# A change to a kernel

A Trainium2 kernel in Tile for eight cores. Each change is traced through the code before it is run; then its result is given, and at the end why.

## The inputs

From the reference program:

~~~python
kernel_name = 'mk_audio_tower_d1_tok_audfeat512_r4_936d05'
~~~

The reference program's inputs, by name, type and shape, before any split over the cores:

~~~text
x: bfloat16 [64, 32, 250]
L0_tok_W_ve: bfloat16 [128, 32]
L0_tok_b_ve: bfloat16 [128]
L0_tok_W_lin: bfloat16 [128, 128]
L0_tok_b_lin: bfloat16 [128]
L0_attn_w_qkv: bfloat16 [384, 128]
L0_attn_w_out: bfloat16 [128, 128]
L0_attn_b_out: bfloat16 [128]
L0_ffn_attn_w: bfloat16 [128, 1]
L0_ffn_attn_b: bfloat16 [1]
L0_ffn_gate_w: bfloat16 [128, 8]
L0_ffn_gate_b: bfloat16 [8]
L0_ffn_w1: bfloat16 [8, 128, 512]
L0_ffn_b1: bfloat16 [8, 512]
L0_ffn_w2: bfloat16 [8, 512, 128]
L0_ffn_b2: bfloat16 [8, 128]
~~~

## The kernel

This version passes the check below.

~~~python
import math
from contextlib import ExitStack
import numpy as np
import ml_dtypes
import concourse.bass as bass
import concourse.tile as tile
from concourse import mybir
from concourse.libnrt import (
    PhysicalAddress,
    get_dma_mask_from_physical,
    logical_to_physical_core_id,
)
F32 = mybir.dt.float32
BF = mybir.dt.bfloat16
U32 = mybir.dt.uint32
ACTF = mybir.ActivationFunctionType
ALU = mybir.AluOpType
AX = mybir.AxisListType
T = 250
HT = 125
D = 128
NB = 8
NH = 8
NE = 8
ALPHA = 0.1
DECAY = -math.log(0.9)
EPS = 1e-5
LIMIT = 64.0
def input_shard_spec():
    return {"x": (("core_a", "core_b", "hbm"), None, None)}
def _smoothing():
    a = np.zeros((T, T))
    a[0, 0] = 1.0
    for t in range(1, T):
        a[t] = (1 - ALPHA) * a[t - 1]
        a[t, t] += ALPHA
    m = 0.5 * (a + a[::-1, ::-1])
    d = np.zeros((T, T))
    for t in range(1, T):
        d[t, t] = 1.0
        d[t, t - 1] = -1.0
    return m @ d
def _consts():
    p = np.arange(128)
    eye = np.eye(128)
    cen = eye - 1.0 / 128
    mdt = _smoothing().T
    md = np.zeros((128, 2, T))
    md[:HT] = mdt.reshape(2, HT, T).transpose(1, 0, 2)
    diag = np.zeros((128, HT))
    k = np.arange(HT)
    diag[:HT] = np.exp(DECAY * np.maximum(k[:, None] - k[None, :], 0))
    q = np.arange(T)
    fq = np.zeros((128, T))
    fk = np.zeros((128, T))
    for j in range(4):
        r = 32 * j + 16
        fq[r] = 1.0
        fk[r] = np.where(q < HT, -q, 0)
        fq[r + 1] = (q >= HT)
        fk[r + 1] = np.where(q >= HT, -q, 0)
        fq[r + 2] = np.where(q < HT, -q, 0)
        fk[r + 2] = (q >= HT)
        fk[r + 3] = 1.0
    row0 = np.zeros((128, T))
    row0[0] = 1.0
    oc = np.full((128, 2), 1.0 / 128)
    dadd = np.zeros((128, HT))
    dadd[:HT] = np.maximum(k[:, None] - k[None, :], 0)
    bm = (p[:, None] // 32 == p[None, :] // 32).astype(float)
    a = np.concatenate([eye, cen, md.reshape(128, 2 * T)], axis=1)
    b = np.concatenate([diag, p[:, None], fq, fk, row0, oc, dadd, np.zeros((128, 1)), bm], axis=1)
    return a.astype(ml_dtypes.bfloat16), b.astype(ml_dtypes.bfloat16)
def op(engine, dur, alloc=None, wait=(), sets=(), free=(), lag=0.0):
    return {engine: dur} if dur else engine, alloc, wait, sets, free, lag
class Scheduler:
    LAT = 0.2
    SELF = 0.13
    WINDOW = 0.05
    def __init__(self, slots):
        self.busy = {e: 0.0 for e in ("PE", "ACT", "DVE", "POOL", "SP")}
        self.events, self.tasks = {}, []
        self.slots = {s: (0.0, None) for s in slots}
        self.slot, self.slot_of, self.turn = None, {}, 0
    def take(self, kind, fallback):
        if self.slot is not None and self.slot[0] in kind:
            return self.slot
        self.turn += 1
        return fallback[self.turn % len(fallback)]
    def add(self, prio, gen):
        self._next([prio, len(self.tasks), gen, None, (0.0, None)])
    def _next(self, task):
        try:
            task[3] = next(task[2])
            if task not in self.tasks:
                self.tasks.append(task)
        except StopIteration:
            if task in self.tasks:
                self.tasks.remove(task)
    def _after(self, point, engine):
        t, e = point
        return t if e is None else t + (self.SELF if e == engine and e != "PE" else 0.0 if e == engine else self.LAT)
    def _start(self, task, engine, _):
        _, alloc, wait, _, _, _ = task[3]
        t = max(self.busy[engine], self._after(task[4], engine))
        for w in wait:
            if w not in self.events:
                return None
            t = max(t, self._after(self.events[w], engine))
        slot = None
        if alloc is not None:
            free = [(self._after(v, engine), k) for k, v in self.slots.items() if k[0] in alloc and v is not None]
            if not free:
                return None
            f, slot = min(free)
            t = max(t, f)
        return t, slot
    def run(self):
        while self.tasks:
            ready = []
            for task in self.tasks:
                for option in task[3][0].items():
                    st = self._start(task, *option)
                    if st is not None:
                        ready.append((st[0] + option[1], st[0], task, st[1], option))
            best = {}
            for r in ready:
                if id(r[2]) not in best or r[0] < best[id(r[2])][0]:
                    best[id(r[2])] = r
            ready = list(best.values())
            first = min(ready, key=lambda r: r[1])
            engine = first[4][0]
            _, t, task, slot, (engine, dur) = min(
                (r for r in ready if r[4][0] == engine and r[1] <= first[1] + self.WINDOW),
                key=lambda r: (r[2][0], r[1]),
            )
            _, _, _, sets, free, lag = task[3]
            self.engine = engine
            end = t + dur
            self.busy[engine] = end
            for name in sets:
                self.events[name] = (end + lag, engine)
            task[4] = (end, engine)
            if slot is not None:
                self.slots[slot] = None
            self.slot = slot
            self._next(task)
            self.slot = None
            for tl in free:
                self.slots[self.slot_of.pop(tl())] = (end, engine)
            yield
def kernel(tc, ins, outs):
    nc = tc.nc
    PE, DVE, ACT, POOL, SP = nc.tensor, nc.vector, nc.scalar, nc.gpsimd, nc.sync
    out = outs[0]
    ca_np, cb_np = _consts()
    ca_d = nc.inline_tensor(ca_np, name="const_a")
    cb_d = nc.inline_tensor(cb_np, name="const_b")
    with ExitStack() as st:
        cp = st.enter_context(tc.sbuf_pool(name="consts", bufs=1))
        wk = st.enter_context(tc.sbuf_pool(name="work", bufs=2))
        ps_sc = st.enter_context(tc.psum_pool(name="ps_sc", bufs=1))
        ps_o = st.enter_context(tc.psum_pool(name="ps_o", bufs=1))
        ps_m = st.enter_context(tc.psum_pool(name="ps_m", bufs=1))
        sch = Scheduler([("sc", 0), ("sc", 1), ("po", 0), ("m", 0), ("m", 1), ("m", 2)])
        psum_of = [("m", i) for i in range(3)]
        pools = {"sc": ps_sc, "po": ps_o, "m": ps_m}
        def mt(shape, dt, name, kinds=("m",)):
            slot = sch.take(kinds, psum_of)
            tl = pools[slot[0]].tile(shape, dt, name=name, tag="%s%d" % slot)
            sch.slot_of[name_of(tl)] = slot
            return tl
        def name_of(tl):
            return id(tl)
        def rel(tl):
            return lambda: name_of(tl)
        nc.scalar.preload_act_table_set("exp_and_others")
        x_sb = cp.tile([128, 2, T], BF, name="x_sb")
        SP.dma_start(out=x_sb[:], in_=ins["x"][:, :, :].rearrange("(g b) c t -> (b c) g t", g=2))
        ca = cp.tile([128, 256 + 2 * T], BF, name="ca")
        ACT.dma_start(out=ca[:], in_=ca_d[:, :])
        ident = ca[:, 0:128]
        cen = ca[:, 128:256]
        mdt = ca[:, 256:].rearrange("p (c t) -> p c t", c=2)
        wlin = cp.tile([128, 128], BF, name="wlin")
        ACT.dma_start(out=wlin[:], in_=ins["L0_tok_W_lin"][:, :])
        wve = cp.tile([128, 32], BF, name="wve")
        ACT.dma_start(out=wve[:], in_=ins["L0_tok_W_ve"][:, :])
        wqkv = cp.tile([128, 3, 128], BF, name="wqkv")
        SP.dma_start(out=wqkv[:], in_=ins["L0_attn_w_qkv"][:, :].rearrange("(i o) h -> o i h", i=3))
        cb = cp.tile([128, 126 + 3 * T + 2 + HT + 1 + 128], BF, name="cb")
        SP.dma_start(out=cb[:], in_=cb_d[:, :])
        ediag = cb[0:HT, 0:HT]
        fq = cb[:, 126:126 + T]
        fk = cb[:, 126 + T:126 + 2 * T]
        row0 = cb[:, 126 + 2 * T:126 + 3 * T]
        dadd = cb[0:HT, 126 + 3 * T + 2:126 + 3 * T + 2 + HT]
        bmask = cb[:, 126 + 3 * T + 3 + HT:]
        onec = cb[:, 126 + 3 * T:126 + 3 * T + 1]
        bcol = cp.tile([128, 3], BF, name="bcol")
        for i, nm in enumerate(["L0_tok_b_ve", "L0_tok_b_lin", "L0_attn_b_out"]):
            SP.dma_start(out=bcol[:, i:i + 1], in_=ins[nm][:].rearrange("(p o) -> p o", o=1))
        wout = cp.tile([128, 128], BF, name="wout")
        SP.dma_start(out=wout[:], in_=ins["L0_attn_w_out"][:, :])
        aw = cp.tile([128, 1], BF, name="aw")
        SP.dma_start(out=aw[:], in_=ins["L0_ffn_attn_w"][:, :])
        gw_b = cp.tile([128, NE], BF, name="gw_b")
        SP.dma_start(out=gw_b[:], in_=ins["L0_ffn_gate_w"][:, :])
        gb_b = cp.tile([128, NE], BF, name="gb_b")
        SP.dma_start(
            out=gb_b[:],
            in_=ins["L0_ffn_gate_b"][:].rearrange("(o e) -> o e", o=1).to_broadcast([128, NE]),
        )
        w2p = cp.tile([128, 4, 256], BF, name="w2p")
        POOL.memset(w2p[:], 0.0)
        wq_p = cp.tile([128, 8, 32], BF, name="wq_p")
        POOL.memset(wq_p[:], 0.0)
        wk_p = cp.tile([128, 8, 32], BF, name="wk_p")
        POOL.memset(wk_p[:], 0.0)
        brow = cp.tile([HT, 256], BF, name="brow")
        NQ = 4
        qpads, vaugs = [], []
        for i in range(NQ):
            qp = cp.tile([128, 2, 2, T], BF, name=f"qpad{i}")
            (POOL if i == 0 else DVE).memset(qp[:], 0.0)
            qpads.append(qp)
            va = cp.tile([HT, 2, NH, 17], BF, name=f"vaug{i}")
            POOL.memset(va[:, :, :, 16:17], 1.0)
            vaugs.append(va)
        gls = [cp.tile([HT, 2, 2, 9], BF, name=f"gl{i}") for i in range(4)]
        for gl in gls:
            POOL.memset(gl[:], 1.0)
        mhalf = cp.tile([HT, 4], F32, name="mhalf")
        POOL.memset(mhalf[:], -0.5)
        b1p = cp.tile([128, 512], BF, name="b1p")
        DVE.memset(b1p[:], 0.0)
        b2p = cp.tile([128, 128], BF, name="b2p")
        DVE.memset(b2p[:], 0.0)
        SP.dma_start(out=b1p[0:NE, :], in_=ins["L0_ffn_b1"][:, :])
        SP.dma_start(out=b2p[0:NE, :], in_=ins["L0_ffn_b2"][:, :])
        NH_BUF = 3
        hbufs = []
        for i in range(NH_BUF):
            hb = cp.tile([128, 4, 256], BF, name=f"hbuf{i}")
            POOL.memset(hb[:, :, T:256], 0.0)
            hbufs.append(hb)
        fqb = cp.tile([128, NB, 2, T], BF, name="fqb")
        POOL.tensor_copy(fqb[:].rearrange("p b g t -> p (b g) t"), fq.unsqueeze(1).to_broadcast([128, 2 * NB, T]))
        w1s = [cp.tile([128, 512], BF, name=f"w1s{i}") for i in range(2 * NB)]
        w2s = [cp.tile([128, 4, 128], BF, name=f"w2s{i}") for i in range(2 * NB)]
        xT_ps = mt([HT, 2, 2, 128], BF, "xT_ps")
        for g in range(2):
            for c in range(2):
                PE.transpose(xT_ps[:, c, g, :], x_sb[:, g, c * HT:(c + 1) * HT], ident)
        xT = cp.tile([HT, 2, 2, 128], BF, name="xT")
        ACT.copy(xT[:], xT_ps[:])
        for i, dst in enumerate([wq_p, wk_p]):
            t_ps = mt([128, 128], F32, "wt_ps")
            PE.matmul(t_ps[:], lhsT=wqkv[:, i, :], rhs=ident, start=True, stop=True)
            DVE.tensor_copy(dst[:, :, 0:16], t_ps[:].rearrange("p (h d) -> p h d", h=8))
        wl_ps = mt([128, 256], F32, "wl_ps")
        PE.matmul(wl_ps[:], lhsT=wlin[:], rhs=ca[:, 0:256], start=True, stop=True)
        wl = cp.tile([128, 256], BF, name="wl")
        DVE.tensor_copy(wl[:], wl_ps[:])
        wve4 = cp.tile([128, 4, 32], BF, name="wve4")
        DVE.tensor_copy(wve4[:], wve[:].unsqueeze(1).to_broadcast([128, 4, 32]))
        xs_ps = mt([128, 2, T], F32, "xs_ps")
        for g in range(2):
            for c in range(2):
                PE.matmul(
                    xs_ps[:, g, :], lhsT=xT[:, c, g, :], rhs=mdt[0:HT, c, :],
                    start=(g == 0 and c == 0), stop=(c == 1), skip_group_check=True,
                )
        xs = cp.tile([128, 2, T], BF, name="xs")
        ACT.copy(xs[:], xs_ps[:])
        w2_ps = mt([128, 256], F32, "w2_ps")
        PE.matmul(w2_ps[:], lhsT=wve4[:].rearrange("p a b -> p (a b)"), rhs=wl[:], start=True, stop=True)
        for s in range(4):
            if s < 2:
                DVE.tensor_copy(w2p[32 * s:32 * s + 32, s, :], w2_ps[32 * s:32 * s + 32, :])
            else:
                ACT.copy(w2p[32 * s:32 * s + 32, s, :], w2_ps[32 * s:32 * s + 32, :])
        def prep_bias():
            bt_ps = mt([128, 4], F32, "bt_ps")
            PE.matmul(bt_ps[:, 0:1], lhsT=wl[:, 0:128], rhs=bcol[:, 0:1], start=True, stop=False, skip_group_check=True)
            PE.matmul(bt_ps[:, 0:1], lhsT=ident, rhs=bcol[:, 1:2], start=False, stop=True, skip_group_check=True)
            PE.matmul(bt_ps[:, 1:2], lhsT=wl[:, 0:128], rhs=bcol[:, 0:1], start=False, stop=False, skip_group_check=True)
            PE.matmul(bt_ps[:, 1:2], lhsT=ident, rhs=bcol[:, 1:2], start=False, stop=False, skip_group_check=True)
            PE.matmul(bt_ps[:, 1:2], lhsT=ident, rhs=bcol[:, 2:3], start=False, stop=True, skip_group_check=True)
            DVE.tensor_copy(btok[:], bt_ps[:, 0:2])
            bc_ps = mt([128, 2], F32, "bc_ps")
            PE.matmul(bc_ps[:], lhsT=cen, rhs=btok[:], start=True, stop=True)
            DVE.tensor_copy(bc[:], bc_ps[:])
        btok = cp.tile([128, 2], BF, name="btok")
        bc = cp.tile([128, 2], F32, name="bc")
        def prep_v():
            t_ps = mt([128, 128], F32, "wt_ps")
            PE.matmul(t_ps[:], lhsT=wqkv[:, 2, :], rhs=ident, start=True, stop=True)
            DVE.tensor_copy(wv[:], t_ps[:])
        def prep_rest():
            yield op("PE", 0.15, alloc="m")
            wo_ps = mt([128, 256], F32, "wo_ps")
            PE.matmul(wo_ps[:], lhsT=wout[:], rhs=ca[:, 0:256], start=True, stop=True)
            yield op("DVE", 0.33, free=[rel(wo_ps)])
            DVE.tensor_copy(wo[:], wo_ps[:])
            yield op("PE", 0.1, alloc="m")
            br_ps = mt([HT, 128], F32, "br_ps")
            PE.matmul(br_ps[:], lhsT=btok[:, 1:2].to_broadcast([128, HT]), rhs=ident, start=True, stop=True)
            yield op("DVE", 0.4, free=[rel(br_ps)])
            DVE.tensor_copy(brow[:].rearrange("p (j o) -> p j o", j=2), br_ps[:].unsqueeze(1).to_broadcast([HT, 2, 128]))
            yield op("POOL", 0.5, sets=["rest"])
            POOL.tensor_copy(awb[:], aw[:].to_broadcast([128, 128]))
            POOL.tensor_copy(gaw[:, 0:NE], gw_b[:])
            POOL.tensor_copy(gaw[:, NE:NE + 1], aw[:])
            POOL.tensor_copy(gb[:], gb_b[:])
            POOL.tensor_copy(iota[:], cb[:, 125:126])
        wv = cp.tile([128, 128], BF, name="wv")
        wo = cp.tile([128, 256], BF, name="wo")
        awb = cp.tile([128, 128], BF, name="awb")
        gaw = cp.tile([128, NE + 1], BF, name="gaw")
        gb = cp.tile([128, NE], F32, name="gb")
        iota = cp.tile([128, 1], F32, name="iota")
        def layernorm(src_ps, bias_col, dst, own='', sets=()):
            yield op("ACT", 0.56, free=[rel(src_ps)])
            hc = wk.tile([128, 2, T], BF, name="hc", tag="hc" + own, bufs=2 if own else 5)
            ACT.activation(hc[:], src_ps[:, :, :], ACTF.Identity, bias=bias_col)
            yield op("DVE", 0.33)
            sq = wk.tile([128, 2, T], BF, name="sq", tag="sq" + own, bufs=2 if own else 4)
            DVE.tensor_tensor(out=sq[:], in0=hc[:], in1=hc[:], op=ALU.mult)
            yield op("PE", 0.2, alloc="m")
            var_ps = mt([HT, 4], F32, "var_ps")
            for i in range(2):
                for c in range(2):
                    PE.matmul(
                        var_ps[:, 2 * i + c:2 * i + c + 1], lhsT=sq[:, i, c * HT:(c + 1) * HT],
                        rhs=onec, start=(i == 0 and c == 0), stop=True, skip_group_check=True,
                    )
            yield op("DVE", 0.07, free=[rel(var_ps)])
            var = wk.tile([HT, 4], F32, name="var", tag="var" + own, bufs=4)
            DVE.tensor_scalar(out=var[:], in0=var_ps[:], scalar1=EPS, scalar2=None, op0=ALU.add)
            yield op("POOL", 0.98)
            rs = wk.tile([HT, 4], BF, name="rs", tag="rs" + own, bufs=4)
            POOL.tensor_tensor(out=rs[:], in0=var[:], in1=mhalf[:], op=ALU.pow)
            yield op("PE", 0.26, alloc="m")
            rb_ps = mt([128, 2, T], F32, "rb_ps")
            for i in range(2):
                for c in range(2):
                    PE.matmul(
                        rb_ps[:, i, c * HT:(c + 1) * HT],
                        lhsT=rs[:, 2 * i + c:2 * i + c + 1].to_broadcast([HT, 128]),
                        rhs=ident[0:HT, 0:HT], start=(i == 0 and c == 0), stop=True, skip_group_check=True,
                    )
            yield op("DVE", 0.59, free=[rel(rb_ps)], sets=sets)
            DVE.tensor_tensor(out=dst[:], in0=hc[:], in1=rb_ps[:, :, :], op=ALU.mult)
        flag = cp.tile([1, 1], U32, name="flag")
        def guard_check():
            gm = []
            for w_p in (wq_p, wk_p):
                g_ps = mt([128, 2, 128], F32, "gm_ps")
                for g in range(2):
                    w = w_p[:, 4 * g:4 * g + 4, :].rearrange("p a b -> p (a b)")
                    PE.matmul(g_ps[:, g, :], lhsT=w, rhs=w, start=(g == 0), stop=True, skip_group_check=True)
                g_sb = wk.tile([128, 2, 128], BF, name="gm", tag="gm")
                DVE.tensor_tensor(out=g_sb[:], in0=g_ps[:], in1=bmask.unsqueeze(1).to_broadcast([128, 2, 128]), op=ALU.mult)
                gm.append(g_sb)
            yield 1
            bs = []
            for x, y in ((0, 1), (1, 0)):
                b_ps = mt([128, 2, 128], F32, "gb_ps")
                for g in range(2):
                    PE.matmul(b_ps[:, g, :], lhsT=gm[x][:, g, :], rhs=gm[y][:, g, :],
                              start=(g == 0), stop=True, skip_group_check=True)
                b_sb = wk.tile([128, 2, 128], BF, name="gB", tag="gB")
                ACT.copy(b_sb[:], b_ps[:])
                bs.append(b_sb)
            yield 1
            b2_ps = []
            for x, y in ((1, 0), (0, 1)):
                b_ps = mt([128, 2, 128], F32, "gb2_ps")
                for g in range(2):
                    PE.matmul(b_ps[:, g, :], lhsT=bs[x][:, g, :], rhs=bs[y][:, g, :],
                              start=(g == 0), stop=True, skip_group_check=True)
                b2_ps.append(b_ps)
            b2 = wk.tile([128, 2, 128], F32, name="gB2", tag="gB2", bufs=1)
            ACT.copy(b2[:], b2_ps[0][:])
            yield 1
            rows = wk.tile([128, 2], F32, name="rows", tag="rows", bufs=1)
            prod = wk.tile([128, 2, 128], F32, name="prod", tag="prod", bufs=1)
            for g in range(2):
                DVE.scalar_tensor_tensor(out=prod[:, g, :], in0=b2[:, g, :], scalar=1.0, in1=b2_ps[1][:, g, :],
                                         op0=ALU.mult, op1=ALU.mult, accum_out=rows[:, g:g + 1])
            hm = wk.tile([128, 4], F32, name="hm", tag="hm", bufs=1)
            DVE.tensor_copy(hm[:], bmask[:, 0::32])
            yield 1
            tr_ps = mt([1, 2, 4], F32, "tr_ps")
            for g in range(2):
                PE.matmul(tr_ps[:, g, :], lhsT=rows[:, g:g + 1], rhs=hm[:], start=(g == 0), stop=True, skip_group_check=True)
            yield 1
            ok = wk.tile([1, 8], F32, name="ok", tag="ok", bufs=1)
            DVE.tensor_scalar(out=ok[:], in0=tr_ps[:].rearrange("p g h -> p (g h)"), scalar1=(4.0 * LIMIT / D) ** 8,
                              scalar2=None, op0=ALU.is_le)
            okm = wk.tile([1, 1], F32, name="okm", tag="okm", bufs=1)
            DVE.tensor_reduce(out=okm[:], in_=ok[:], axis=AX.X, op=ALU.min)
            DVE.tensor_scalar(out=flag[:], in0=okm[:], scalar1=-1.0, scalar2=1.0, op0=ALU.mult, op1=ALU.add)
        def true_row_max():
            nonlocal psum_of
            psum_of = [("sc", i) for i in range(2)]
            mm = cp.tile([HT, 2, 2, 4, 32], BF, name="mm")
            DVE.memset(mm[:], 0.0)
            with tc.For_i(0, 4, 1) as i:
                h_ps = mt([128, 2, T], F32, "h_ps")
                for a in range(2):
                    PE.matmul(h_ps[:, a, :], lhsT=w2p[:, bass.ds(i, 1), 128:256].rearrange("p s o -> p (s o)"),
                              rhs=xs[:, a, :], start=(a == 0), stop=True, skip_group_check=True)
                nx = wk.tile([128, 2, T], BF, name="nx", tag="nx", bufs=1)
                for _ in layernorm(h_ps, bc[:, 0:1], nx, 'x'):
                    pass
                for a in range(2):
                    q_ps = mt([128, 2, T], F32, "q_ps")
                    k_ps = mt([128, 2, T], F32, "k_ps")
                    for g in range(2):
                        PE.matmul(q_ps[:, g, :], lhsT=wq_p[:, 4 * g:4 * g + 4, :].rearrange("p a b -> p (a b)"),
                                  rhs=nx[:, a, :], start=(g == 0), stop=True, skip_group_check=True)
                        PE.matmul(k_ps[:, g, :], lhsT=wk_p[:, 4 * g:4 * g + 4, :].rearrange("p a b -> p (a b)"),
                                  rhs=nx[:, a, :], start=(g == 0), stop=True, skip_group_check=True)
                    qx = wk.tile([128, 2, T], BF, name="qx", tag="qx", bufs=1)
                    DVE.scalar_tensor_tensor(
                        out=qx[:], in0=q_ps[:], scalar=1.0 / (4.0 * DECAY),
                        in1=fq.unsqueeze(1).to_broadcast([128, 2, T]), op0=ALU.mult, op1=ALU.add,
                    )
                    kx = wk.tile([128, 2, T], BF, name="kx", tag="kx", bufs=1)
                    DVE.tensor_tensor(out=kx[:], in0=k_ps[:], in1=fk.unsqueeze(1).to_broadcast([128, 2, T]), op=ALU.add)
                    qp = qpads[0]
                    for j in range(4):
                        DVE.tensor_copy(qp[32 * j:32 * j + 32, :, j % 2, :], qx[32 * j:32 * j + 32, :, :])
                    for g in range(2):
                        for j in range(4):
                            for c in range(2):
                                e_ps = mt([HT, T], F32, "e_ps")
                                rows = slice(64 * (j // 2), 64 * (j // 2) + 64)
                                PE.matmul(e_ps[:], lhsT=qp[rows, g, j % 2, c * HT:(c + 1) * HT], rhs=kx[rows, g, :],
                                          start=True, stop=False, skip_group_check=True)
                                PE.matmul(e_ps[:, c * HT:(c + 1) * HT], lhsT=dadd, rhs=ident[0:HT, 0:HT],
                                          start=False, stop=True, skip_group_check=True)
                                DVE.tensor_reduce(out=mm[:, c, g, j, 19:20], in_=e_ps[:], axis=AX.X, op=ALU.max, negate=True)
                    f_ps = mt([128, 2, T], F32, "f_ps")
                    for g in range(2):
                        for c in range(2):
                            PE.matmul(f_ps[:, g, c * HT:(c + 1) * HT], lhsT=mm[:, c, g].rearrange("p a b -> p (a b)"),
                                      rhs=ident[0:HT, 0:HT], start=(g == 0 and c == 0), stop=True, skip_group_check=True)
                    DVE.tensor_tensor(
                        out=fqb[:, bass.ds(i + 4 * a, 1), :, :].rearrange("p b g t -> p (b g) t"), in0=f_ps[:],
                        in1=fq.unsqueeze(1).to_broadcast([128, 2, T]), op=ALU.add,
                    )
            psum_of = [("m", i) for i in range(3)]
        n1 = [cp.tile([128, 2, T], BF, name=f"n1_{p}") for p in range(NB // 2)]
        n2 = [cp.tile([128, 2, T], BF, name=f"n2_{p}") for p in range(NB // 2)]
        attnT = [cp.tile([128, T], BF, name=f"attnT{b}") for b in range(NB)]
        oh = cp.tile([128, 2, NB], BF, name="oh")
        b1c = cp.tile([128, 4, 2 * NB], F32, name="b1c")
        gts = cp.tile([128, NB, 2], F32, name="gts")
        idx = cp.tile([128, NB, 8], U32, name="idx")
        def stage_ln1(p):
            yield op("PE", 0.26, alloc="m")
            h_ps = mt([128, 2, T], F32, "h_ps")
            for i in range(2):
                b = 2 * p + i
                PE.matmul(
                    h_ps[:, i, :], lhsT=w2p[:, b % 4, 128:256], rhs=xs[:, b // 4, :],
                    start=(i == 0), stop=True, skip_group_check=True,
                )
            yield from layernorm(h_ps, bc[:, 0:1], n1[p], sets=[("n1", p)])
        q_of, k_of = {}, {}
        def stage_q(b):
            nT = n1[b // 2][:, b % 2, :]
            yield op("PE", 0.26, alloc="m", wait=[("n1", b // 2)] + [("pv", 4 * (b - NQ) + 3)] * (b >= NQ))
            q_ps = mt([128, 2, T], F32, "q_ps")
            for g in range(2):
                PE.matmul(
                    q_ps[:, g, :], lhsT=wq_p[:, 4 * g:4 * g + 4, :].rearrange("p a b -> p (a b)"), rhs=nT,
                    start=(g == 0), stop=True, skip_group_check=True,
                )
            yield op("DVE", 0.59, free=[rel(q_ps)])
            q_sb = wk.tile([128, 2, T], BF, name="q_sb", tag="q_sb", bufs=4)
            DVE.scalar_tensor_tensor(
                out=q_sb[:], in0=q_ps[:], scalar=1.0 / (4.0 * DECAY),
                in1=fqb[:, b, :, :], op0=ALU.mult, op1=ALU.add,
            )
            qp = qpads[b % NQ]
            q_of[b] = qp
            for j in range(4):
                yield op("POOL", 0.54, sets=[("q", b)] if j == 3 else ())
                if b == 0 and j % 2:
                    ACT.copy(qp[32 * j:32 * j + 32, :, j % 2, :], q_sb[32 * j:32 * j + 32, :, :])
                else:
                    POOL.tensor_copy(qp[32 * j:32 * j + 32, :, j % 2, :], q_sb[32 * j:32 * j + 32, :, :])
        def stage_k(b):
            nT = n1[b // 2][:, b % 2, :]
            yield op("PE", 0.26, alloc="m", wait=[("n1", b // 2)] + [("pv", 4 * (b - NQ) + 3)] * (b >= NQ))
            k_ps = mt([128, 2, T], F32, "k_ps")
            for g in range(2):
                PE.matmul(
                    k_ps[:, g, :], lhsT=wk_p[:, 4 * g:4 * g + 4, :].rearrange("p a b -> p (a b)"), rhs=nT,
                    start=(g == 0), stop=True, skip_group_check=True,
                )
            yield op("DVE", 0.59, free=[rel(k_ps)], sets=[("k", b)])
            k_sb = wk.tile([128, 2, T], BF, name="k_sb", tag="k_sb", bufs=5)
            DVE.tensor_tensor(
                out=k_sb[:], in0=k_ps[:], in1=fk.unsqueeze(1).to_broadcast([128, 2, T]), op=ALU.add
            )
            k_of[b] = k_sb
        def stage_v(b):
            nT = n1[b // 2][:, b % 2, :]
            va = vaugs[b % NQ]
            yield op("PE", 0.13, alloc="m", wait=[("n1", b // 2)] + [("pv", 4 * (b - NQ) + 3)] * (b >= NQ))
            v_ps = mt([HT, 2, 128], F32, "v_ps")
            for c in range(2):
                PE.matmul(
                    v_ps[:, c, :], lhsT=nT[:, c * HT:(c + 1) * HT], rhs=wv[:],
                    start=(c == 0), stop=True, skip_group_check=True,
                )
            yield op("DVE", 0.33, free=[rel(v_ps)], sets=[("v", b)])
            DVE.tensor_copy(va[:, :, :, 0:16], v_ps[:].rearrange("p c (h d) -> p c h d", h=8))
        outs_ps = {}
        def attention(t):
            b, c, g = t // 4, t // 2 % 2, t % 2
            yield op("PE", 0.4, alloc=("sc",),
                     wait=[("q", b), ("k", b)] + [("score", t - 1)] * (t > 0), sets=[("score", t)])
            qp, k_sb, va = q_of[b], k_of[b], vaugs[b % NQ]
            sc = mt([128, 2, 512], F32, "sc", ("sc",))
            for jj in range(2):
                rows = slice(64 * jj, 64 * jj + 64)
                PE.matmul(
                    sc[0:HT, jj, 0:500], lhsT=k_sb[rows, g, c * HT:(c + 1) * HT],
                    rhs=qp[rows, g, :, :].rearrange("p a t -> p (a t)"),
                    start=True, stop=True, skip_group_check=True,
                )
            yield op("ACT", 0.884, free=[rel(sc)], wait=[("exp", t - 1)] * (t > 0), sets=[("exp", t)])
            pt = wk.tile([HT, 4, T], BF, name="pt", tag="pt", bufs=8)
            ACT.activation(
                pt[:].rearrange("p (a j) t -> p a (j t)", a=2), sc[0:HT, :, 0:500], ACTF.Exp, scale=DECAY
            )
            yield op({"DVE": 0.33, "POOL": 0.65}, None)
            (DVE if sch.engine == "DVE" else POOL).tensor_tensor(
                out=pt[:, :, c * HT:(c + 1) * HT], in0=pt[:, :, c * HT:(c + 1) * HT],
                in1=ediag.unsqueeze(1).to_broadcast([HT, 4, HT]), op=ALU.mult,
            )
            yield op("PE", 0.21, alloc=("po",) if t % 4 == 0 else None, wait=[("v", b)] + [("pv", t - 1)] * (t > 0),
                     sets=[("pv", t)])
            if t % 4 == 0:
                outs_ps[b] = mt([128, 2, NH, 17], F32, "po", ("po",))
            po = outs_ps[b]
            for j in range(4):
                h = 4 * g + j
                for qc in range(2):
                    PE.matmul(
                        po[:, qc, h, :], lhsT=pt[:, j, 122 * qc:122 * qc + 128], rhs=va[:, c, h, :],
                        start=(c == 0 and g == 0 and j == 0 and qc == 0), stop=(c == 1),
                        skip_group_check=True,
                    )
        def attn_out(b):
            yield op("DVE", 0.165, wait=[("pv", 4 * b + 3)])
            po = outs_ps.pop(b)
            rec = wk.tile([128, 2, NH], F32, name="rec", tag="rec", bufs=3)
            DVE.reciprocal(rec[:], po[:, :, :, 16])
            yield op("DVE", 0.335, free=[rel(po)])
            a_sb = wk.tile([128, 2, NH, 16], BF, name="a_sb", tag="a_sb", bufs=3)
            DVE.tensor_tensor(
                out=a_sb[:], in0=po[:, :, :, 0:16], in1=rec[:].unsqueeze(3).to_broadcast([128, 2, NH, 16]),
                op=ALU.mult,
            )
            yield op("PE", 0.13, alloc="m")
            at_ps = mt([128, 2, 128], BF, "at_ps")
            for qc in range(2):
                PE.transpose(at_ps[:, qc, :], a_sb[:, qc].rearrange("p h d -> p (h d)"), ident)
            yield op("DVE", 0.26, free=[rel(at_ps)], sets=[("at", b)])
            DVE.tensor_copy(attnT[b][:, 0:HT], at_ps[:, 0, 0:HT])
            DVE.tensor_copy(attnT[b][:, HT:T], at_ps[:, 1, 3:128])
        loaded = [False] * (NB // 2)
        mxs = {}
        def stage_max(p):
            yield op("PE", 0.26, alloc="m", wait=[("n2", p)])
            s_ps = mt([128, 2, T], F32, "s_ps")
            PE.matmul(s_ps[:].rearrange("p a t -> p (a t)"), lhsT=awb[:],
                      rhs=n2[p][:].rearrange("p a t -> p (a t)"), start=True, stop=True)
            yield op("DVE", 0.585, free=[rel(s_ps)], sets=[("mx", p)])
            mx_s = wk.tile([128, 2], F32, name="mx_s", tag="mx_s", bufs=4)
            DVE.tensor_reduce(out=mx_s[:], in_=s_ps[:], axis=AX.X, op=ALU.max)
            mxs[p] = mx_s
        def stage_post(p):
            yield op("PE", 0.52, alloc="m", wait=[("at", 2 * p), ("at", 2 * p + 1), "rest"])
            r_ps = mt([128, 2, T], F32, "r_ps")
            for i in range(2):
                b = 2 * p + i
                PE.matmul(r_ps[:, i, :], lhsT=w2p[:, b % 4, 128:256], rhs=xs[:, b // 4, :],
                          start=(i == 0), stop=False, skip_group_check=True)
                PE.matmul(r_ps[:, i, :], lhsT=wo[:, 128:256], rhs=attnT[b][:],
                          start=False, stop=True, skip_group_check=True)
            yield from layernorm(r_ps, bc[:, 1:2], n2[p], sets=[("n2", p)])
            yield op("PE", 0.2, alloc="m")
            gs_ps = mt([HT, 2, 2, 9], F32, "gs_ps")
            for i in range(2):
                for c in range(2):
                    PE.matmul(gs_ps[:, i, c, :], lhsT=n2[p][:, i, c * HT:(c + 1) * HT], rhs=gaw[:],
                              start=(i == 0 and c == 0), stop=True, skip_group_check=True)
            yield op("DVE", 0.1)
            g_sb = gls[p]
            DVE.tensor_copy(g_sb[:, :, :, 0:8], gs_ps[:, :, :, 0:8])
            yield op("DVE", 0.07, wait=[("mx", p)], free=[rel(gs_ps)])
            sd = wk.tile([HT, 2, 2], F32, name="sd", tag="sd", bufs=4)
            DVE.tensor_tensor(out=sd[:], in0=gs_ps[:, :, :, 8],
                              in1=mxs[p][0:HT, :].unsqueeze(2).to_broadcast([HT, 2, 2]), op=ALU.subtract)
            e = wk.tile([HT, 4], BF, name="e", tag="e", bufs=4)
            yield from small_exp(e[:], sd[:].rearrange("p i c -> p (i c)"), HT, 4, p < NEXP, ())
            yield op("PE", 0.25, alloc="m")
            lg_ps = mt([128, 2, 9], F32, "lg_ps")
            for i in range(2):
                for c in range(2):
                    PE.matmul(lg_ps[:, i, :], lhsT=e[:, 2 * i + c:2 * i + c + 1].to_broadcast([HT, 128]),
                              rhs=g_sb[:, i, c, :], start=(i == 0 and c == 0), stop=(c == 1), skip_group_check=True)
            n, b0 = 2, 2 * p
            yield op("DVE", 0.08)
            rse = wk.tile([128, 2, 1], F32, name="rse", tag="rse", bufs=4)
            DVE.reciprocal(rse[:], lg_ps[:, :, 8:9])
            yield op("DVE", 0.28, free=[rel(lg_ps)])
            lg = wk.tile([128, n, NE], F32, name="lg", tag="lg", bufs=4)
            for i in range(2):
                DVE.scalar_tensor_tensor(out=lg[:, i, :], in0=lg_ps[:, i, 0:8], scalar=rse[:, i, :], in1=gb[:],
                                         op0=ALU.mult, op1=ALU.add)
            yield op("DVE", 0.16)
            mx = wk.tile([128, n, 8], F32, name="mx", tag=f"mx{n}", bufs=4)
            bs = [b0, b0 + 1]
            for i, b in enumerate(bs):
                DVE.max(mx[:, i, :], lg[:, i, :])
            yield op("DVE", 0.16, sets=[("idx", p)])
            for i, b in enumerate(bs):
                DVE.max_index(idx[:, b, :], mx[:, i, :], lg[:, i, :])
            sch.add(20 + 2 * p, loads(p))
            df = wk.tile([128, n * 8], F32, name="df", tag=f"df{n}", bufs=4)
            yield op("DVE", 0.08)
            DVE.tensor_tensor(out=df[:].rearrange("p (a e) -> p a e", a=n), in0=mx[:],
                              in1=mx[:, :, 0:1].to_broadcast([128, n, 8]), op=ALU.subtract)
            sch.add(29, stage_hot(p))
            ex = wk.tile([128, n, 8], F32, name="ex", tag=f"ex{n}", bufs=4)
            yield from small_exp(ex[:].rearrange("p a e -> p (a e)"), df[:], 128, n * 8, p < NEXP, [("ex", p)])
            yield op("DVE", 0.16)
            z = wk.tile([128, n], F32, name="z", tag=f"z{n}", bufs=4)
            DVE.tensor_reduce(out=z[:], in_=ex[:], axis=AX.X, op=ALU.add)
            z2 = wk.tile([128, n], F32, name="z2", tag=f"z2{n}", bufs=4)
            DVE.tensor_tensor(out=z2[:], in0=ex[:, :, 0], in1=ex[:, :, 1], op=ALU.add)
            yield op("DVE", 0.07)
            z3 = wk.tile([128, n], F32, name="z3", tag=f"z3{n}", bufs=4)
            DVE.scalar_tensor_tensor(out=z3[:], in0=z[:], scalar=1e-9, in1=z2[:], op0=ALU.mult, op1=ALU.add)
            yield op("DVE", 0.08)
            rz = wk.tile([128, n], F32, name="rz", tag=f"rz{n}", bufs=4)
            DVE.reciprocal(rz[:], z3[:])
            yield op("DVE", 0.08, sets=[("gts", p)])
            DVE.tensor_tensor(out=gts[:, b0:b0 + n, :], in0=ex[:, :, 0:2],
                              in1=rz[:].unsqueeze(2).to_broadcast([128, n, 2]), op=ALU.mult)
        def loads(p):
            for b in (2 * p, 2 * p + 1):
                for k in range(2):
                    yield op("SP", 1.3, wait=[("idx", p)], sets=[("w", b, k)], lag=2.2)
                    ex_id = SP.value_load(idx[0:1, b, k:k + 1], min_val=0, max_val=NE - 1)
                    SP.dma_start(
                        out=w1s[2 * b + k][:],
                        in_=ins["L0_ffn_w1"][bass.ds(ex_id, 1), :, :].rearrange("e d h -> d (e h)"),
                    )
                    SP.dma_start(
                        out=w2s[2 * b + k][:],
                        in_=ins["L0_ffn_w2"][bass.ds(ex_id, 1), :, :].rearrange("e (p c) o -> p (e c) o", c=4),
                    )
            loaded[p] = True
        def stage_hot(p):
            n, b0 = 2, 2 * p
            yield op("DVE", 0.07, wait=[("idx", p)])
            idf = wk.tile([128, n, 2], F32, name="idf", tag=f"idf{n}", bufs=4)
            DVE.tensor_copy(idf[:], idx[:, b0:b0 + n, 0:2])
            yield op("DVE", 0.13, sets=[("oh", p)])
            DVE.tensor_scalar(out=oh[:, :, b0:b0 + n].rearrange("p k b -> p b k"), in0=idf[:], scalar1=iota[:],
                              scalar2=None, op0=ALU.is_equal)
            yield op("PE", 0.1, alloc="m")
            bs_ps = mt([128, 4, 2, n], F32, "bs_ps")
            for c in range(4):
                PE.matmul(bs_ps[:, c].rearrange("p k b -> p (k b)"), lhsT=b1p[:, c::4],
                          rhs=oh[:, :, b0:b0 + n], start=(c == 0), stop=True, skip_group_check=True)
            yield op("DVE", 0.08, free=[rel(bs_ps)], sets=[("b1", p)])
            DVE.tensor_copy(b1c[:].rearrange("p c (k b) -> p c k b", k=2)[:, :, :, b0:b0 + n], bs_ps[:])
        NEXP = 2
        def small_exp(dst, src, m, n, direct, sets):
            yield op("ACT", 0.1, sets=sets)
            if direct:
                ACT.activation(dst, src, ACTF.Exp)
                return
            th = wk.tile([m, n], F32, name="th", tag=f"th{n}", bufs=4)
            ACT.activation(th[:], src, ACTF.Tanh, scale=0.5)
            yield op("DVE", 0.07)
            den = wk.tile([m, n], F32, name="den", tag=f"den{n}", bufs=4)
            DVE.tensor_scalar(out=den[:], in0=th[:], scalar1=-1.0, scalar2=1.0, op0=ALU.mult, op1=ALU.add)
            yield op("DVE", 0.17 if n > 4 else 0.1)
            rden = wk.tile([m, n], F32, name="rden", tag=f"rden{n}", bufs=4)
            DVE.reciprocal(rden[:], den[:])
            yield op("DVE", 0.08)
            DVE.scalar_tensor_tensor(out=dst, in0=th[:], scalar=1.0, in1=rden[:], op0=ALU.add, op1=ALU.mult)
        ys = {}
        def ffn(u):
            b, k = u // 2, u % 2
            p = b // 2
            nT = n2[p][:, b % 2, :]
            w1k = w1s[2 * b + k]
            yield op("PE", 1.03 if k == 0 and b < 4 else 0.52, alloc=("sc",), wait=[("n2", p), ("w", b, k), ("oh", p), ("score", 4 * NB - 1)]
                     + [("hid", u - 1)] * (u > 0), sets=[("hid", u)])
            h_ps = mt([128, 2, 512], F32, "h_ps", ("sc",))
            on_pe = k == 0 and b < 4
            for c in range(4):
                o = h_ps[:, c // 2, (c % 2) * T:(c % 2) * T + T]
                PE.matmul(o, lhsT=w1k[:, c::4], rhs=nT, start=(c % 2 == 0), stop=not on_pe, skip_group_check=True)
                if on_pe:
                    PE.matmul(o, lhsT=b1p[:, c::4], rhs=oh[:, 0, b:b + 1].to_broadcast([128, T]),
                              start=False, stop=True, skip_group_check=True)
            h_sb = hbufs[u % NH_BUF]
            before = [("exp", 4 * NB - 1)] + [("ex", q) for q in range(NEXP)] + [("gelu", u - 1)] * (u > 0) + [("out", u - NH_BUF)] * (u >= NH_BUF)
            if on_pe:
                yield op("ACT", 0.93, wait=before, sets=[("gelu", u)], free=[rel(h_ps)])
                ACT.activation(
                    h_sb[:, :, 0:T].rearrange("p (a j) t -> p a j t", a=2),
                    h_ps[:, :, 0:500].rearrange("p a (j t) -> p a j t", j=2), ACTF.Gelu,
                )
            elif k == 0:
                yield op("DVE", 1.1, wait=[("b1", p)], free=[rel(h_ps)])
                hb = wk.tile([128, 4, T], BF, name="hb", tag="hb")
                DVE.tensor_tensor(
                    out=hb[:].rearrange("p (a j) t -> p a j t", a=2),
                    in0=h_ps[:, :, 0:500].rearrange("p a (j t) -> p a j t", j=2),
                    in1=b1c[:, :, b].rearrange("p (a j) -> p a j", a=2).unsqueeze(3).to_broadcast([128, 2, 2, T]),
                    op=ALU.add,
                )
                yield op("ACT", 0.93, wait=before, sets=[("gelu", u)])
                ACT.activation(h_sb[:, :, 0:T], hb[:], ACTF.Gelu)
            else:
                yield op("ACT", 1.41, wait=before + [("b1", p)], free=[rel(h_ps)], sets=[("gelu", u)])
                for c in range(4):
                    ACT.activation(h_sb[:, c, 0:T], h_ps[:, c // 2, (c % 2) * T:(c % 2) * T + T], ACTF.Gelu,
                                   bias=b1c[:, c, NB + b:NB + b + 1])
        def ffn_out(u):
            b, k = u // 2, u % 2
            h_sb = hbufs[u % NH_BUF]
            yield op("PE", 0.7, alloc=("po", "m") if k == 0 else None, wait=[("gelu", u)] + [("out", u - 1)] * (u > 0),
                     sets=[("out", u)])
            if k == 0:
                ys[b] = mt([128, 2, 2, 128], F32, "y_ps", ("po", "m"))
            y_ps = ys[b]
            for j in range(2):
                for c in range(4):
                    PE.matmul(
                        y_ps[:, k, j, :], lhsT=h_sb[:, c, j::2], rhs=w2s[2 * b + k][:, c, :],
                        start=(k == 0 and c == 0 and j == 0), stop=False, skip_group_check=True,
                    )
                PE.matmul(y_ps[:, k, j, :], lhsT=oh[:, k, b:b + 1].to_broadcast([128, 128]), rhs=b2p[:],
                          start=False, stop=True, skip_group_check=True)
        def combine(b):
            p = b // 2
            yield op("ACT", 0.48, wait=[("out", 2 * b + 1)], free=[lambda: name_of(ys[b])], sets=[("eo", b)])
            y_ps = ys[b]
            eo = wk.tile([HT, 2, 256], BF, name="eo", tag="eo")
            ACT.activation(eo[:], y_ps[0:HT].rearrange("p k j o -> p k (j o)"), ACTF.Gelu)
            yield op("POOL", 0.5, wait=[("gts", p)])
            eb = wk.tile([HT, 256], F32, name="eb", tag="eb")
            POOL.tensor_scalar(out=eb[:], in0=eo[:, 0, :], scalar1=gts[0:HT, b, 0:1], scalar2=None, op0=ALU.mult)
            yield op("POOL", 0.5)
            POOL.tensor_tensor(out=eb[:], in0=eb[:], in1=brow[:], op=ALU.add)
            yield op("DVE", 0.4, wait=[("res", b)], free=[lambda: name_of(res[b])])
            acc = wk.tile([HT, 256], F32, name="acc", tag="acc")
            DVE.scalar_tensor_tensor(
                out=acc[:], in0=eo[:, 1, :], scalar=gts[0:HT, b, 1:2], in1=res[b][:].rearrange("p j o -> p (j o)"),
                op0=ALU.mult, op1=ALU.add,
            )
            yield op("DVE", 0.34)
            r = round_of(b)
            DVE.tensor_tensor(out=o_sb[r][:, b - R0[r], :], in0=eb[:], in1=acc[:], op=ALU.add)
            if b == R0[r] + RN[r] - 1:
                send(tc, cc, r, o_sb, gath)
                pending.append(r)
        res = {}
        def residual(b):
            yield op("PE", 0.27, alloc="m", wait=[("out", 2 * b + 1)], sets=[("res", b)])
            r_ps = mt([HT, 2, 128], F32, "r1_ps")
            for j in range(2):
                PE.matmul(r_ps[:, j, :], lhsT=xs[:, b // 4, j::2], rhs=w2p[:, b % 4, 0:128],
                          start=(j == 0), stop=False, skip_group_check=True)
                PE.matmul(r_ps[:, j, :], lhsT=attnT[b][:, j::2], rhs=wo[:, 0:128],
                          start=False, stop=True, skip_group_check=True)
            res[b] = r_ps
        RN = [2, 2, 1, 1, 1, 1]
        R0 = [sum(RN[:r]) for r in range(len(RN))]
        o_sb = [cp.tile([HT, n, 256], BF, name=f"o_sb{r}") for r, n in enumerate(RN)]
        gath = [cp.tile([HT, 8, n, 256], BF, name=f"gath{r}") for r, n in enumerate(RN)]
        out_v = out[:, :, :].rearrange("(r b) (p j) o -> p r b (j o)", r=8, j=2)
        def round_of(b):
            return max(r for r in range(len(RN)) if R0[r] <= b)
        with tc.collective(
            replica_groups=[list(range(8))], shared_outs=[g[:] for g in gath], sems=len(RN)
        ) as cc:
            E = mybir.EngineType
            with tc.manual_schedule(engines={E.Activation, E.PE, E.DVE, E.Pool, E.SP}):
                pending = []
                QL, KL, VL, LL, AL, PP = 6, 5, 3, 16, 2, [14, 20, 26, 28]
                def step(gen, n=1):
                    for _ in range(n):
                        next(gen, None)
                ln0, ln1, gc = stage_ln1(0), stage_ln1(1), guard_check()
                step(gc)
                prep_bias()
                step(ln0, 3)
                step(gc)
                step(ln0, 2)
                step(gc)
                step(ln0, 2)
                step(ln1, 3)
                step(gc, 2)
                step(ln0, 1)
                prep_v()
                step(ln1, 1)
                step(gc, 9)
                step(ln0, 2)
                step(ln1, 2)
                unsafe = nc.values_load(flag[0:1, 0:1], min_val=0, max_val=1)
                with tc.If(unsafe > 0):
                    true_row_max()
                for gen in (stage_q(0), stage_k(0), stage_v(0)):
                    step(gen, 9)
                step(ln1, 9)
                for name in (("n1", 0), ("n1", 1), ("q", 0), ("k", 0), ("v", 0)):
                    sch.events[name] = (0.0, None)
                sch.add(8, prep_rest())
                for p in (2, 3):
                    sch.add(8 * p - LL, stage_ln1(p))
                for b in range(1, NB):
                    sch.add(4 * b - QL, stage_q(b))
                    sch.add(4 * b - KL, stage_k(b))
                    sch.add(4 * b - VL, stage_v(b))
                for t in range(4 * NB):
                    sch.add(t, attention(t))
                for b in range(NB):
                    sch.add(4 * b + AL, attn_out(b))
                for p in range(NB // 2):
                    sch.add(PP[p], stage_post(p))
                    sch.add(PP[p], stage_max(p))
                for u in range(2 * NB):
                    sch.add(30 + u, ffn(u))
                    sch.add(32 + u, ffn_out(u))
                for b in range(NB):
                    sch.add(32 + 2 * b, combine(b))
                    sch.add(32 + 2 * b, residual(b))
                for _ in sch.run():
                    if pending and loaded[-1]:
                        store(tc, cc, pending, RN, R0, o_sb, gath, out_v)
                        pending.clear()
def send(tc, cc, r, o_sb, gath):
    for arm in tc.SwitchCoreId([mybir.EngineType.Pool], n=256):
        rank = arm.logical % 8
        if rank == 0:
            continue
        base = arm.logical - rank
        par = arm.node_id_4 & 1
        phys0 = logical_to_physical_core_id(base, par, trn_type="TRN2")
        pa = PhysicalAddress.from_phys(phys0)
        cc.remote_dma(
            gath[r][:, rank], o_sb[r][:], remote_sem=cc.sems[r], pid=pa.pnc, routing_id=pa.rid,
            dma_engine_mask=get_dma_mask_from_physical(int(arm) % 128, phys0),
        )
def store(tc, cc, rounds, RN, R0, o_sb, gath, out_v):
    nc = tc.nc
    for arm in tc.SwitchCoreId([mybir.EngineType.Pool, mybir.EngineType.SP], n=256):
        rank = arm.logical % 8
        if rank:
            continue
        par = arm.node_id_4 & 1
        phys = [logical_to_physical_core_id(arm.logical + k, par, trn_type="TRN2") for k in range(8)]
        total = sum(bin(get_dma_mask_from_physical(p, phys[0])).count("1") for p in phys[1:])
        for r in rounds:
            n, b0 = RN[r], R0[r]
            nc.sync.dma_start(out=out_v[:, 0, b0:b0 + n, :], in_=o_sb[r][:])
            if r == 0:
                cc.wait_entry_barrier(synchronizes=[g[:] for g in gath])
            cc.wait_inc(cc.sems[r], total, acquire=[gath[r][:]])
            for i in range(n):
                nc.sync.dma_start(out=out_v[:, 1:8, b0 + i, :], in_=gath[r][:, 1:8, i, :])
~~~

## The check

Each version is built for the chip and then run in the instruction-level simulator with its race detector on. The run must end, and the outputs must be finite and agree with the reference within bounds. A version can fail by a data race, a semaphore race, a deadlock, NaN or inf, wrong values, a read of memory that it has not written, or a refusal by the build. The simulator fills memory that was never written with NaN and refuses most reads of bytes that still belong to an earlier tile. Tile gives a tile its slot at its first write; tiles of one tag take their slots in the order in which the code first writes them, while other ready work may be reordered; a deadlock over slots is found when the kernel is built.

## Change 1, to the kernel above

~~~diff
--- before.py
+++ after.py
@@ -87,8 +87,12 @@
             return self.slot
         self.turn += 1
         return fallback[self.turn % len(fallback)]
-    def add(self, prio, gen):
-        self._next([prio, len(self.tasks), gen, None, (0.0, None)])
+    def add(self, prio, gen, want=None):
+        task = [prio, len(self.tasks), gen, want, (0.0, None)]
+        if want is None:
+            self._next(task)
+        else:
+            self.tasks.append(task)
     def _next(self, task):
         try:
             task[3] = next(task[2])
@@ -807,7 +811,8 @@
                 QL, KL, VL, LL, AL, PP = 6, 5, 3, 16, 2, [14, 20, 26, 28]
                 def step(gen, n=1):
                     for _ in range(n):
-                        next(gen, None)
+                        want = next(gen, None)
+                    return want
                 ln0, ln1, gc = stage_ln1(0), stage_ln1(1), guard_check()
                 step(gc)
                 prep_bias()
@@ -823,14 +828,14 @@
                 step(ln1, 1)
                 step(gc, 9)
                 step(ln0, 2)
-                step(ln1, 2)
+                want = step(ln1, 1)
                 unsafe = nc.values_load(flag[0:1, 0:1], min_val=0, max_val=1)
                 with tc.If(unsafe > 0):
                     true_row_max()
                 for gen in (stage_q(0), stage_k(0), stage_v(0)):
                     step(gen, 9)
-                step(ln1, 9)
-                for name in (("n1", 0), ("n1", 1), ("q", 0), ("k", 0), ("v", 0)):
+                sch.add(0, ln1, want)
+                for name in (("n1", 0), ("q", 0), ("k", 0), ("v", 0)):
                     sch.events[name] = (0.0, None)
                 sch.add(8, prep_rest())
                 for p in (2, 3):
~~~

### Trace

1. The diff, hunk by hunk.
   - `Scheduler.add` gains `want=None`. With a want, the task is appended with that op already in place and the generator is not advanced.
   - `step` now returns the last value that `next` gave.
   - `step(ln1, 2)` before the flag load becomes `want = step(ln1, 1)`.
   - `step(ln1, 9)` after the q/k/v of batch 0 becomes `sch.add(0, ln1, want)`, and `("n1", 1)` leaves the pre-set events. The objects touched are ln1's `hc`, `var_ps`, its PSUM tag, `var`, `rs`, `rb_ps` and `n1[1]`.

2. `add` with a want. Does a task without a first `_next` work in `run`? The list is `[0, 0, ln1, want, (0.0, None)]`, the same five fields that `_start` reads. `if want is None` keeps the old path for the other callers. `want` must be an op tuple, since `task[3][0].items()` is read; step 3 finds which one it is.

3. ln1's yields are PE (h_ps), ACT (hc), DVE (sq), PE (var), DVE (var), POOL (rs), PE (rb), DVE (final): eight in all. `step(ln1, 3)` emits the h_ps matmuls and hc and stops at the sq yield. `step(ln1, 1)` emits sq and stops at `yield op("PE", 0.2, alloc="m")`. The changed `step(ln1, 1)` is the fifth `next`: it emits the four var matmuls into `var_ps` and stops at `yield op("DVE", 0.07, free=[rel(var_ps)])`. So `want` is that DVE op, a valid tuple. The passing code made a sixth `next` here, which emitted `DVE.tensor_scalar(out=var[:], in0=var_ps[:], ...)`, the only read of `var_ps`. That read now lies after the point of `sch.add`.

4. Event `("n1", 1)`. Could a reader of `n1[1]` be emitted before its write? `stage_q(2)`, `stage_k(2)` and `stage_v(2)` wait on `("n1", 1)`, and `stage_ln1` passes `sets=[("n1", p)]` to the last layernorm op. With the name absent, `_start` returns None, so the readers are held until ln1 finishes. This closes.

5. First trip of `run`. All `busy` values are 0.0 and ln1 is the first element of `tasks`, with priority 0 and start 0. `min(ready, key=r[1])` returns the first of equals, so the engine is DVE, and among DVE candidates priority 0 wins. The var `tensor_scalar` is the first instruction that `run` emits. Then `self.slot_of.pop(tl())` finds the slot recorded by `mt`, and `slots` gets (end, DVE). The bookkeeping inside `run` is consistent: no other scheduled task takes the slot before that read.

6. The allocations between the fifth `next` and `run` do not go through `slots`. `take` there uses `self.turn += 1` and `fallback[self.turn % len(fallback)]`. Which PSUM tag does `var_ps` have, and who takes it next? Counting `mt` calls: xT 1, the two wt 2 and 3, wl 4, xs 5, w2 6, guard gm 7 and 8, bt 9, bc 10, ln0 h 11, guard gb 12 and 13, ln0 var 14, gb2 15 and 16, ln1 h 17, tr 18, ln0 rb 19, prep_v 20, ln1 var 21. 21 mod 3 = 0, so `var_ps` is in tag `m0`, and `ps_m` has `bufs=1`.

7. `true_row_max` switches `psum_of` to the two sc slots, so it leaves `m0` alone. With the loop body traced once it advances the turn by h, var and rb (3) plus, for each of two `a`, q, k, 16 e and f (19): 41. The turn is 62 on leaving, and `psum_of` is the three m slots again.

8. `stage_q(0)`: `q_ps` is turn 63, 63 mod 3 = 0, tag `m0`. `k_ps` is turn 64, `m1`; `v_ps` is turn 65, `m2`. Even if the count inside the If were different, three consecutive turns over three tags must hit `m0` once. So `q_ps` wants the one slot of `m0` while `var_ps` still has an unissued reader.

9. What does that do to the order? `q_ps`'s first write, the PE matmul with `lhsT=wq_p[...]`, needs the release of `var_ps`, which depends on all its accessors, the var `tensor_scalar` included. In code order DVE has the q_sb `scalar_tensor_tensor` with `in0=q_ps[:]`, the k_sb add, the v copy, and only then the var `tensor_scalar`. All of this stands under `tc.manual_schedule(engines={... E.PE, E.DVE ...})`, so DVE keeps the written order. The Trainium skill's PSUM page calls the VectorE queue strict FIFO, so a blocked q_sb holds everything behind it.

10. The cycle, then: PE q matmul waits for the var read on DVE; the var read is behind q_sb on DVE; q_sb waits for the PE q matmul. Could the var read be moved ahead? Only if DVE were left to a reordering scheduler, and the manual block names DVE. In the passing code the var read preceded q_sb, so the same `m0` rotation was met after the release.

11. Other places, briefly. ln1's remaining `rs`, `rb_ps` and `dst` are emitted in `run`, with `rb_ps` allocated through `alloc="m"`; its `hc` tag has five buffers and the later layernorms of p = 2 and 3 add two, so `hc` does not run short. ln0 gets 3 + 2 + 2 + 1 + 2 = 10 nexts for 9 needed, so `n1[0]` is written before `stage_q(0)`. Both close.

12. Weighing. The event handling and the appended task hold up. The fault is the shortened step: `var_ps` keeps tag `m0` across the q/k/v prologue, whose `q_ps` takes that same tag, with the reader queued behind q_sb on DVE. It does not depend on data or timing, and a cycle over a slot is found when the kernel is built. The forecast is a deadlock; the remaining doubt is whether the manual schedule lets DVE go out of written order.

Verdict before the run: it deadlocks (chance of passing: 7 in 100).

### Result

The version deadlocked.

~~~text
concourse.bass_interp.DeadlockException: Deadlock detected!
Tile q_ps_600 (needed by I-601, InstMatmult from kernel.py::483) is waiting for a slot of tag 'm0' of pool 'ps_m' (bufs=1); all of that tag's slots are held by var_ps_375.
If the tiles on a line above must be live at the same time, raise bufs= for their tag or give some of them another tag.
Core 0, ins I-602, InstMatmult from kernel.py::483 deadlocked waiting for instruction I-601, InstMatmult from kernel.py::483 to start in instruction I-602
Core 0, ins I-604, InstTensorScalarPtr from kernel.py::489 deadlocked waiting for instruction I-602, InstMatmult from kernel.py::483 to complete in instruction I-604
Core 0, ins I-604, InstTensorScalarPtr from kernel.py::489 deadlocked waiting for instruction I-601, InstMatmult from kernel.py::483 to complete in instruction I-604
Core 0, ins I-605, InstTensorCopy from kernel.py::500 deadlocked waiting for instruction I-604, InstTensorScalarPtr from kernel.py::489 to complete in instruction I-605
Core 0, ins I-606, InstTensorCopy from kernel.py::498 deadlocked waiting for instruction I-604, InstTensorScalarPtr from kernel.py::489 to complete in instruction I-606
Core 0, ins I-607, InstTensorCopy from kernel.py::500 deadlocked waiting for instruction I-604, InstTensorScalarPtr from kernel.py::489 to complete in instruction I-607
Core 0, ins I-607, InstTensorCopy from kernel.py::500 deadlocked waiting for instruction I-605, InstTensorCopy from kernel.py::500 to start in instruction I-607
Core 0, ins I-608, InstTensorCopy from kernel.py::498 deadlocked waiting for instruction I-604, InstTensorScalarPtr from kernel.py::489 to complete in instruction I-608
Core 0, ins I-608, InstTensorCopy from kernel.py::498 deadlocked waiting for instruction I-606, InstTensorCopy from kernel.py::498 to start in instruction I-608
Core 0, ins I-610, InstMatmult from kernel.py::506 deadlocked wai
~~~

## Trying a fix

Steps 8 to 10 found it: q_ps_600 (I-601, line 483) wants tag 'm0', held by var_ps_375, whose read stands behind I-604 on DVE. The repair emits that read before the prologue; ln1 then enters the scheduler at its POOL op.

~~~diff
--- before.py
+++ after.py
@@ -829,5 +829,5 @@
                 step(gc, 9)
                 step(ln0, 2)
-                want = step(ln1, 1)
+                want = step(ln1, 2)
                 unsafe = nc.values_load(flag[0:1, 0:1], min_val=0, max_val=1)
                 with tc.If(unsafe > 0):
~~~

The sixth next emits the var read and returns the POOL op as want, so m0 is released before q_ps. No prologue PSUM tile keeps an unissued reader, and rb_ps is allocated and freed inside run. The event ("n1", 1) still holds batch 2. ln1's hc, sq and var fit their five, four and four buffers. The remaining risk is a slot or tag order that the changed greedy schedule brings later. Chance of passing: 92 in 100.

The patched version passed the check.

The run confirms that emitting the read of `var_ps` before the prologue removes the slot cycle, and that no second fault shows in the check; the patched version was not run on a chip. The patch cures the fault. It gives up one part of the change, the scheduler's placing of `ln1`'s variance add. The POOL power, the PE broadcast and the last DVE multiply are still scheduled.

## Why change 1 failed

The deciding rule is in the code and the message: a one-slot tag passes on only after the old tile's last reader, so that reader may not be queued behind the new tile's consumer. Before the change, the second `next` of `step(ln1, 2)` emitted the reader ahead of `stage_q(0)`, and the same rotation over the tags was harmless.

On a chip. The build stops while the instructions are being ordered, so no program exists and nothing reaches a chip.

The trace in hindsight. The forecast was right, by the true cause. Steps 6 to 10 decided it: the turn counts 21, 62 and 63 recompute, and the message confirms `m0` for both tiles.

Step 11 counts too few: "the later layernorms of p = 2 and 3 add two" leaves out `stage_post`, which calls `layernorm` with the same tag `hc` for p = 0 to 3. Six more come in `run`, eight in all over five buffers. Its conclusion was therefore not shown there; that `hc` suffices is borne out by the patched version passing. Step 2 has a smaller slip: of the list's five fields `_start` reads only `task[3]` and `task[4]`, which does not change its conclusion.

Steps 9 and 10 took written order on VectorE from the name of `manual_schedule`, an inference. The deadlock bears it out: with the reader free to go ahead of q_sb, this cycle would not have closed.

To carry over. When a generator's step count is cut and its remainder moved past other emitted code, check each PSUM tile left without its reader: count the tag rotation to the next tile of that one-buffer tag, and see whether the delayed reader stands, on an engine kept in written order, behind that tile's first write or behind anything that waits for that write.
